# A change to a kernel

A Trainium2 kernel in Tile for eight cores. Each change is traced through the code before it is run; then its result is given, and at the end why.

## The inputs

From the reference program:

~~~python
kernel_name = 'mk_perceiver_d1_seqx_r2_4ba89f'
~~~

The reference program's inputs, by name, type and shape, before any split over the cores:

~~~text
x: bfloat16 [2, 512, 512]
ctx_1024: bfloat16 [2, 8192, 512]
L0_attn_Wq: bfloat16 [512, 512]
L0_attn_Wkv: bfloat16 [512, 128]
L0_attn_Wo: bfloat16 [512, 512]
L0_attn_norm_w: bfloat16 [512]
L0_attn_norm_b: bfloat16 [512]
L0_attn_out_norm_w: bfloat16 [512]
L0_attn_out_norm_b: bfloat16 [512]
L0_ffn_router_w: bfloat16 [8, 512]
L0_ffn_w_gate: bfloat16 [8, 1024, 512]
L0_ffn_w_up: bfloat16 [8, 1024, 512]
L0_ffn_w_down: bfloat16 [8, 512, 1024]
~~~

## The kernel

This version passes the check below.

~~~python
import concourse.bass as bass
from concourse import mybir
F32 = mybir.dt.float32
F16 = mybir.dt.float16
BF16 = mybir.dt.bfloat16
U32 = mybir.dt.uint32
ACT = mybir.ActivationFunctionType
ALU = mybir.AluOpType
AX = mybir.AxisListType
GROUPS = [list(range(8))]
EPS = 1e-5
NF = 8
def input_shard_spec():
    al = ("core_a", "core_b", "hbm")
    return {
        "ctx_1024": (None, al, None),
        "L0_ffn_w_gate": (None, al, None),
        "L0_ffn_w_up": (None, al, None),
        "L0_ffn_w_down": (None, None, al),
    }
def kernel(tc, ins, outs):
    nc = tc.nc
    x, ctx = ins["x"], ins["ctx_1024"]
    out = outs[0]
    pe, dve, act, pool = nc.tensor, nc.vector, nc.scalar, nc.gpsimd
    with (
        tc.sbuf_pool(name="cst", bufs=1) as cst,
        tc.sbuf_pool(name="wk", bufs=2) as wk,
        tc.sbuf_pool(name="sm", bufs=2) as sm,
        tc.psum_pool(name="ps", bufs=1) as ps,
    ):
        def G():
            return ps.tile([128, 512], F32, name="g", bufs=3)
        def PO():
            return ps.tile([128, 512], F32, name="po", bufs=2)
        def RT(shape=(128, 512), dt=F32):
            return ps.tile(list(shape), dt, name="r", bufs=2)
        def MT(shape=(128, 512), dt=F32):
            return ps.tile(list(shape), dt, name="m", bufs=1)
        xn = [cst.tile([128, 4, 512], BF16, name=f"xn{b}") for b in range(2)]
        cn = [[cst.tile([128, 4, 512], BF16, name=f"cn{b}{c}") for c in range(2)] for b in range(2)]
        ctxT = [[cst.tile([128, 4, 512], BF16, name=f"ctxT{c}" if b == 0 else f"ctxT1{c}") for c in range(2)] for b in range(2)]
        for k in range(4):
            nc.sync.dma_start(out=xn[0][:, k, :], in_=x[0, k * 128:(k + 1) * 128, :])
        def load_ctxT(b, c):
            nc.sync.dma_start_transpose(out=ctxT[b][c][:], in_=ctx[b, c * 512:(c + 1) * 512, :])
        def load_cn(b, c):
            nc.sync.dma_start(out=cn[b][c][:],
                              in_=ctx[b, c * 512:(c + 1) * 512, :].rearrange("(k p) d -> p k d", p=128))
        for c in range(2):
            load_ctxT(0, c)
            load_cn(0, c)
        load_ctxT(1, 0)
        load_ctxT(1, 1)
        warm = cst.tile([128, 512], BF16, name="warm")
        dve.memset(warm[:], 0.0)
        idb = cst.tile([128, 128], BF16, name="idb")
        idf = cst.tile([128, 128], F32, name="idf")
        for t in (idb, idf):
            pool.memset(t[:], 1.0)
            pool.affine_select(out=t[:], in_=t[:], compare_op=ALU.is_equal, fill=0.0, base=0,
                               pattern=[[-1, 128]], channel_multiplier=1)
        mhalf = cst.tile([128, 4], F32, name="mhalf")
        pool.memset(mhalf[:], -0.5)
        idh = cst.tile([128, 128], F16, name="idh")
        pool.tensor_copy(out=idh[:], in_=idf[:])
        onesf = cst.tile([128, 128], F32, name="onesf")
        pool.memset(onesf[:], 1.0)
        onesh = cst.tile([64, 128], F16, name="onesh")
        pool.memset(onesh[:], 1.0)
        nw = cst.tile([128, 4], F32, name="nw")
        nb = cst.tile([128, 4], F32, name="nb")
        rwT = cst.tile([128, 4, 8], F32, name="rwT")
        csr = cst.tile([128, 8], F32, name="csr")
        def warmup(n):
            t = G()
            for i in range(n):
                pe.matmul(t[:], warm[:, 0:128], warm[:], start=True, stop=True)
        def stats(src, eps1, mul, n):
            st = sm.tile([64, 6], F32, name="st" + n)
            dve.bn_stats(out=st[:], in_=src)
            mv = sm.tile([64, 2], F32, name="mv" + n)
            dve.bn_aggr(out=mv[:], in_=st[:])
            r = sm.tile([64, 1], F32, name="r" + n)
            dve.tensor_scalar(out=r[:], in0=mv[:, 1:2], scalar1=mul, scalar2=eps1, op0=ALU.mult, op1=ALU.add)
            pool.tensor_tensor(out=r[:], in0=r[:], in1=mhalf[0:64, 0:1], op=ALU.pow)
            return mv, r
        recv = [cst.tile([128, 4, 512], F32, name=f"recv{b}") for b in range(2)]
        kva = [cst.tile([68, 4, 8, 16], F16, name=f"kva{b}") for b in range(2)]
        vv = [cst.tile([128, 4, 64], F16, name=f"vv{b}") for b in range(2)]
        hsa = [cst.tile([128, 8, 4, 64], BF16, name=f"hsa{b}") for b in range(2)]
        wba = [recv[b][:].rearrange("p a f -> p (a f)").bitcast(F16)
               .rearrange("p (r e t) -> p r e t", r=8, e=8) for b in range(2)]
        yr = [[cst.tile([128, 8, 2, 64], BF16, name=f"yr{b}{i}") for i in range(2)] for b in range(2)]
        fa = [[hsa[b][64 * i:64 * i + 64].rearrange("p r k t -> p r (k t)") for i in range(2)] for b in range(2)]
        ones_col = cst.tile([128, 1], F16, name="ones_col")
        pool.memset(ones_col[:], 1.0)
        for b in range(2):
            pool.memset(kva[b][64:68], 1.0)
        shared = [t[:] for t in recv + vv + hsa + yr[0] + yr[1]] + [t[0:64] for t in kva]
        xT = [cst.tile([128, 4, 512], BF16, name="xT", bufs=2) for b in range(2)]
        rbm = [cst.tile([128, 2, 512], F32, name=f"rbm{b}") for b in range(2)]
        def prep(b):
            for k in range(4):
                tp = (G if b == 0 else PO)() if False else ps.tile([128, 4, 128], BF16, name="r" if k % 2 else "po", bufs=2)
                for j in range(4):
                    pe.transpose(tp[:, j, :], xn[b][:, k, j * 128:(j + 1) * 128], idb[:])
                if b == 0 or k % 2 == 0:
                    act.copy(out=xT[b][:, :, k * 128:(k + 1) * 128], in_=tp[:])
                else:
                    dve.tensor_copy(out=xT[b][:, :, k * 128:(k + 1) * 128], in_=tp[:])
            mv4 = cst.tile([128, 4, 2], F32, name=f"mv4{b}")
            for k in range(4):
                st = sm.tile([128, 6], F32, name=f"sta{k}", bufs=2)
                dve.bn_stats(out=st[:], in_=xn[b][:, k, :])
                dve.bn_aggr(out=mv4[:, k, :], in_=st[:])
            rm = cst.tile([128, 4, 2], F32, name=f"rm{b}")
            dve.tensor_scalar(out=rm[:, :, 0], in0=mv4[:, :, 1], scalar1=EPS, scalar2=None, op0=ALU.add)
            pool.tensor_tensor(out=rm[:, :, 0], in0=rm[:, :, 0], in1=mhalf[:], op=ALU.pow)
            dve.tensor_tensor(out=rm[:, :, 1], in0=mv4[:, :, 0], in1=rm[:, :, 0], op=ALU.mult)
            for s in range(2):
                dg = wk.tile([128, 4, 128], F32, name="dg", bufs=1)
                (dve if b == 0 else pool).tensor_tensor(
                    out=dg[:], in0=idf[:].unsqueeze(1).broadcast_to((128, 4, 128)),
                    in1=rm[:, :, s].unsqueeze(2).broadcast_to((128, 4, 128)), op=ALU.mult)
                pb = ps.tile([128, 512], F32, name="r", bufs=2)
                pe.matmul(pb[:], onesf[:], dg[:].rearrange("p a b -> p (a b)"), start=True, stop=True)
                (act.copy if s else dve.tensor_copy)(out=rbm[b][:, s, :], in_=pb[:])
        def small_transposes():
            tp = MT((128, 2, 4), BF16)
            for i, nme in enumerate(("norm_w", "norm_b")):
                pe.transpose(tp[:, i, :], rows[nme][:], idb[:4, :4])
            dve.tensor_copy(out=nw[:], in_=tp[:, 0, :])
            dve.tensor_copy(out=nb[:], in_=tp[:, 1, :])
            tp = MT((128, 4, 8), BF16)
            for k in range(4):
                pe.transpose(tp[:, k, :], rw[:, k * 128:(k + 1) * 128], idb[:8, :8])
            dve.tensor_copy(out=rwT[:], in_=tp[:])
            pc = MT((128, 8))
            for k in range(4):
                pe.matmul(pc[:], onesf[:], rwT[:, k, :], start=(k == 0), stop=(k == 3))
            dve.tensor_copy(out=csr[:], in_=pc[:])
        def weight_transposes():
            n_ = 0
            for n in ("gate", "up", "down"):
                for e in range(8):
                    tp = ps.tile([128, 4, 128], BF16, name="g", bufs=3)
                    src = wnat[n, e // 4]
                    for j in range(4):
                        pe.transpose(tp[:, j, :], src[:, e % 4, j * 128:(j + 1) * 128], idb[:])
                    if n == "down":
                        o = wdT[e // 4][:, e % 4, :].rearrange("p (j f) -> p j f", j=4)
                    else:
                        o = (wgT if n == "gate" else wuT)[:, :, e * 128:(e + 1) * 128]
                    act.copy(out=o, in_=tp[:]) if n_ % 2 else dve.tensor_copy(out=o, in_=tp[:])
                    n_ += 1
        def gemms(cc, b, sems):
            hT = cst.tile([128, NF, 512], F16, name="hT", bufs=2)
            cs = cst.tile([128, NF], F32, name=f"cs{b}")
            po = {}
            def gemm2(k, f):
                if f == 0:
                    po[k] = PO()
                pe.matmul(po[k][:], hT[:, f, k * 128:(k + 1) * 128], cn[b][f // 4][:, f % 4, :], start=(f == 0), stop=(f == NF - 1))
            def send(k):
                pt = wk.tile([128, 512], F32, name=f"pt{k}", bufs=1)
                dve.scalar_tensor_tensor(out=pt[:], in0=xn[b][:, k, :], scalar=0.125, in1=po[k][:], op0=ALU.mult, op1=ALU.add)
                inc = cc.remote_dma_broadcast_einops(
                    recv[b][:, k, :], pt[:], remote_sem=sems[k], rearrange="R (S p) f -> S (R p) f")
                cc.wait_inc(sems[k], inc, acquire=[recv[b][:, k, :]])
            LAG = 3
            for f in range(NF):
                pg = G()
                for k in range(4):
                    pe.matmul(pg[:], ctxT[b][f // 4][:, k, (f % 4) * 128:(f % 4 + 1) * 128], xT[b][:, k, :],
                              start=(k == 0), stop=(k == 3))
                scr = wk.tile([128, 512], BF16, name="scr", bufs=2)
                act.activation(out=scr[:], in_=cn[b][f // 4][:, f % 4, :], func=ACT.Copy, scale=-1.0, accum_out=cs[:, f:f + 1])
                u = wk.tile([128, 512], F32, name="u", bufs=4)
                dve.tensor_tensor(out=u[:], in0=pg[:], in1=rbm[b][:, 0, :], op=ALU.mult)
                xx = wk.tile([128, 512], F16, name="xx", bufs=4)
                dve.scalar_tensor_tensor(out=xx[:], in0=rbm[b][:, 1, :], scalar=cs[:, f:f + 1], in1=u[:], op0=ALU.mult, op1=ALU.add)
                g = wk.tile([128, 512], F16, name="g", bufs=4)
                act.activation(out=g[:], in_=xx[:], func=ACT.Gelu_apprx_tanh)
                pool.tensor_tensor(out=hT[:, f, :], in0=g[:], in1=xx[:], op=ALU.mult)
                if f >= LAG:
                    for k in range(2):
                        gemm2(k, f - LAG)
            for k in range(2):
                for f in range(NF - LAG, NF):
                    gemm2(k, f)
                send(k)
            for k in range(2, 4):
                for f in range(NF):
                    gemm2(k, f)
                send(k)
        x2 = [cst.tile([64, 512], F32, name=f"x2{b}") for b in range(2)]
        def attention(cc, b, sems):
            nmd = cst.tile([128, 4, 4], F16, name=f"nmd{b}")
            pool.memset(nmd[:], 0.0)
            x1p = MT((64, 512))
            for k in range(4):
                pe.matmul(x1p[:], sel[:, k].rearrange("p a c -> p (a c)"), recv[b][:, k, :], start=(k == 0), stop=(k == 3))
            mv, r = stats(x1p[:], EPS * EPS, 1.0 + EPS, f"b{b}")
            z0 = wk.tile([64, 512], F16, name="z0", bufs=1)
            dve.tensor_scalar(out=z0[:], in0=x1p[:], scalar1=mv[:, 0:1], scalar2=r[:], op0=ALU.subtract, op1=ALU.mult)
            x1 = wk.tile([64, 512], F32, name="x1", bufs=1)
            act.copy(out=x1[:], in_=x1p[:])
            xb = wk.tile([64, 512], F32, name="xb", bufs=1)
            pool.tensor_tensor(out=xb[:], in0=x1[:], in1=onb[:], op=ALU.add)
            zT = wk.tile([128, 4, 64], F16, name="zT", bufs=1)
            tz = RT((128, 4, 64), F16)
            for k in range(4):
                pe.transpose(tz[:, k, :], z0[:, k * 128:(k + 1) * 128], idh[0:64, 0:64])
            for k in range(4):
                if k % 2 == 0:
                    dve.tensor_scalar(out=zT[:, k, :], in0=tz[:, k, :], scalar1=nw[:, k:k + 1], scalar2=nb[:, k:k + 1],
                                      op0=ALU.mult, op1=ALU.add)
                else:
                    act.activation(out=zT[:, k, :], in_=tz[:, k, :], func=ACT.Identity, scale=nw[:, k:k + 1],
                                   bias=nb[:, k:k + 1])
            pk = MT((64, 2, 64))
            for k in range(4):
                pe.matmul(pk[:, 0, :], wkv[:, k, 0:64], zT[:, k, :], start=(k == 0), stop=(k == 3))
            for k in range(4):
                pe.matmul(pk[:, 1, :], zT[:, k, :], wkv[:, k, 64:128], start=(k == 0), stop=(k == 3))
            kk = wk.tile([64, 64], F16, name="kk", bufs=1)
            act.copy(out=kk[:], in_=pk[:, 0, :])
            vk = wk.tile([64, 64], F16, name="vk", bufs=1)
            dve.tensor_copy(out=vk[:], in_=pk[:, 1, :])
            i0 = cc.remote_dma_broadcast_einops(kva[b][0:64], kk[:].rearrange("p (j t) -> p j t", j=4), remote_sem=sems[0], repeat="R p j t -> S p j R t")
            cc.wait_inc(sems[0], i0, acquire=[kva[b][0:64]])
            i1 = cc.remote_dma_broadcast_einops(vv[b][:], vk[:].rearrange_multi_partition("(j p) f -> j p f", j=4), remote_sem=sems[1],
                                                repeat="R j p f -> S (R p) j f")
            cc.wait_inc(sems[1], i1, acquire=[vv[b][:]])
            qTa = cst.tile([68, 8, 64], F16, name=f"qTa{b}")
            pq = RT((128, 4, 64))
            for c in range(4):
                for k in range(4):
                    pe.matmul(pq[:, c, :], wq[:, k, c * 128:(c + 1) * 128], zT[:, k, :], start=(k == 0), stop=(k == 3))
            dve.tensor_scalar(out=qTa[0:64, 0::2, :], in0=pq[0:64], scalar1=0.125, scalar2=None, op0=ALU.mult)
            act.activation(out=qTa[0:64, 1::2, :], in_=pq[64:128], func=ACT.Copy, scale=0.125)
            for hp in range(4):
                s = RT()
                pe.matmul(s[:], qTa[0:64, 2 * hp:2 * hp + 2, :].rearrange("p a t -> p (a t)"),
                          kva[b][0:64].rearrange("p j r t -> p (j r t)"), start=True, stop=True)
                dve.tensor_reduce(out=nmd[:, hp, hp:hp + 1], in_=s[:], axis=AX.X, op=ALU.max, negate=True)
            nmT = MT((4, 4, 128))
            for hp in range(4):
                pe.matmul(nmT[:, hp, :], nmd[:, hp, :], idh[:], start=True, stop=True)
            act.copy(out=qTa[64:68].rearrange("p (c a) t -> p c (a t)", c=4), in_=nmT[:])
            pav = MT((128, 4, 65))
            for j in range(4):
                st = RT()
                pe.matmul(st[:], kva[b][:, j].rearrange("p r t -> p (r t)"),
                          qTa[:].rearrange("p h t -> p (h t)"), start=True, stop=True)
                p = wk.tile([128, 512], F16, name="p", bufs=4)
                act.activation(out=p[:], in_=st[:], func=ACT.Exp)
                for hp in range(4):
                    pe.matmul(pav[:, hp, 0:64], p[:, hp * 128:(hp + 1) * 128], vv[b][:, j, :],
                              start=(j == 0 and hp == 0), stop=False, skip_group_check=True)
                    pe.matmul(pav[:, hp, 64:65], p[:, hp * 128:(hp + 1) * 128], ones_col[:],
                              start=False, stop=(j == 3 and hp == 3), skip_group_check=True)
            rl = sm.tile([128, 4], F32, name="rl")
            dve.reciprocal(out=rl[:], in_=pav[:, :, 64])
            on = wk.tile([128, 4, 64], F16, name="on", bufs=1)
            dve.tensor_tensor(out=on[:], in0=pav[:, :, 0:64], in1=rl[:].unsqueeze(2).broadcast_to((128, 4, 64)), op=ALU.mult)
            to = RT((64, 4, 128), F16)
            for hp in range(4):
                pe.transpose(to[:, hp, :], on[:, hp, :], idh[:])
            oT = wk.tile([128, 4, 64], F16, name="oT", bufs=1)
            dve.tensor_copy(out=oT[0:64], in_=to[:, :, 0:64])
            act.copy(out=oT[64:128], in_=to[:, :, 64:128])
            po = RT((64, 512))
            for c in range(4):
                pe.matmul(po[:], oT[:, c, :], wo[:, c, :], start=(c == 0), stop=(c == 3))
            mv, r = stats(po[:], EPS, 1.0, f"c{b}")
            t = wk.tile([64, 512], F32, name="t", bufs=1)
            dve.scalar_tensor_tensor(out=t[:], in0=po[:], scalar=mv[:, 0:1], in1=onw[:], op0=ALU.subtract, op1=ALU.mult)
            dve.scalar_tensor_tensor(out=x2[b][:], in0=t[:], scalar=r[:], in1=xb[:], op0=ALU.mult, op1=ALU.add)
        def router(cc, b, sems):
            th = MT((128, 4, 64))
            for k in range(4):
                pe.transpose(th[:, k, :], x2[b][:, k * 128:(k + 1) * 128], idf[0:64, 0:64])
            mv, r = stats(x2[b][:], EPS, 1.0, f"d{b}")
            hs = wk.tile([64, 512], BF16, name="hs", bufs=1)
            dve.tensor_scalar(out=hs[:], in0=x2[b][:], scalar1=mv[:, 0:1], scalar2=r[:], op0=ALU.subtract, op1=ALU.mult)
            x2T = wk.tile([128, 4, 64], F32, name="x2T", bufs=1)
            act.copy(out=x2T[:], in_=th[:])
            tb = RT((128, 4, 64), BF16)
            for k in range(4):
                pe.transpose(tb[:, k, :], hs[:, k * 128:(k + 1) * 128], idb[0:64, 0:64])
            hsb = wk.tile([128, 4, 64], BF16, name="hsb", bufs=1)
            act.copy(out=hsb[:], in_=tb[:])
            i0 = cc.remote_dma_broadcast_einops(hsa[b][:], hsb[:], remote_sem=sems[0], repeat="R p k t -> S p R k t")
            cc.wait_inc(sems[0], i0, acquire=[hsa[b][:]])
            pl = MT((64, 8))
            for k in range(4):
                pe.matmul(pl[:], x2T[:, k, :], rwT[:, k, :], start=(k == 0), stop=(k == 3))
            lg = sm.tile([64, 8], F32, name="lg")
            dve.scalar_tensor_tensor(out=lg[:], in0=csr[0:64], scalar=mv[:, 0:1], in1=pl[:], op0=ALU.mult, op1=ALU.subtract)
            dve.tensor_scalar(out=lg[:], in0=lg[:], scalar1=r[:], scalar2=-1.0, op0=ALU.mult, op1=ALU.mult)
            top = sm.tile([64, 8], F32, name="top")
            dve.max(out=top[:], in_=lg[:])
            ix = sm.tile([64, 8], U32, name="ix")
            dve.max_index(out=ix[:], in_max=top[:], in_values=lg[:])
            ixf = sm.tile([64, 2], F32, name="ixf")
            dve.tensor_copy(out=ixf[:], in_=ix[:, 0:2])
            S28 = (64, 2, 8)
            lg2 = lg[:].unsqueeze(1).broadcast_to(S28)
            tm2 = top[:, 0:2].unsqueeze(2).broadcast_to(S28)
            oh = sm.tile([64, 2, 8], F32, name="oh")
            dve.tensor_tensor(out=oh[:], in0=iota8[0:64].unsqueeze(1).broadcast_to(S28),
                              in1=ixf[:].unsqueeze(2).broadcast_to(S28), op=ALU.is_equal)
            d = sm.tile([64, 2, 8], F32, name="d")
            dve.tensor_tensor(out=d[:], in0=lg2, in1=tm2, op=ALU.subtract)
            e = sm.tile([64, 2, 8], F32, name="e")
            dve.tensor_scalar(out=e[:], in0=d[:], scalar1=0.0, scalar2=None, op0=ALU.min)
            act.activation(out=e[:], in_=e[:], func=ACT.Exp)
            fa_ = sm.tile([64, 2, 8], F32, name="fa_")
            dve.scalar_tensor_tensor(out=fa_[:], in0=lg2, scalar=-1.0, in1=tm2, op0=ALU.mult, op1=ALU.max)
            kp = sm.tile([64, 2, 8], F32, name="kp")
            dve.scalar_tensor_tensor(out=kp[:], in0=fa_[:], scalar=-0.02, in1=d[:], op0=ALU.mult, op1=ALU.is_le)
            dve.scalar_tensor_tensor(out=kp[:, 1], in0=oh[:, 0], scalar=1.0, in1=kp[:, 1], op0=ALU.is_lt, op1=ALU.mult)
            dve.tensor_tensor(out=e[:], in0=e[:], in1=kp[:], op=ALU.mult)
            sg = sm.tile([64, 2], F32, name="sg")
            dve.tensor_reduce(out=sg[:], in_=e[:], axis=AX.X, op=ALU.add)
            dve.tensor_scalar(out=sg[:], in0=sg[:], scalar1=2.0, scalar2=None, op0=ALU.mult)
            dve.reciprocal(out=sg[:], in_=sg[:])
            W = sm.tile([64, 8], F32, name="W")
            dve.tensor_scalar(out=W[:], in0=oh[:, 0], scalar1=sg[:, 0:1], scalar2=None, op0=ALU.mult)
            dve.scalar_tensor_tensor(out=W[:], in0=oh[:, 1], scalar=sg[:, 1:2], in1=W[:], op0=ALU.mult, op1=ALU.add)
            dw = wk.tile([64, 8, 64], F16, name="dw", bufs=1)
            dve.tensor_tensor(out=dw[:], in0=idh[0:64, 0:64].unsqueeze(1).broadcast_to((64, 8, 64)),
                              in1=W[:].unsqueeze(2).broadcast_to((64, 8, 64)), op=ALU.mult)
            pw = RT()
            pe.matmul(pw[:], onesh[:], dw[:].rearrange("p e t -> p (e t)"), start=True, stop=True)
            wb = wk.tile([128, 8, 64], F16, name="wb", bufs=1)
            act.copy(out=wb[:].rearrange("p e t -> p (e t)"), in_=pw[:])
            i1 = cc.remote_dma_broadcast_einops(wba[b], wb[:], remote_sem=sems[1], repeat="R p e t -> S p R e t")
            cc.wait_inc(sems[1], i1, acquire=[wba[b]])
        def moe(cc, b, sems):
            ha = cst.tile([128, 8, 512], BF16, name="hT", bufs=2)
            for e in range(8):
                pg, pu = G(), PO()
                for w_, p_ in ((wgT, pg), (wuT, pu)):
                    for k in range(4):
                        pe.matmul(p_[:].rearrange("p (r t) -> p r t", r=8), w_[:, k, e * 128:(e + 1) * 128],
                                  hsa[b][:, :, k, :], start=(k == 0), stop=(k == 3))
                th = wk.tile([128, 512], F32, name="th", bufs=2)
                act.activation(out=th[:], in_=pg[:], func=ACT.Tanh, scale=0.5)
                a = wk.tile([128, 512], F32, name="u", bufs=4)
                dve.scalar_tensor_tensor(out=a[:], in0=th[:], scalar=1.0, in1=pg[:], op0=ALU.add, op1=ALU.mult)
                m = wk.tile([128, 512], F32, name="m", bufs=2)
                dve.tensor_tensor(out=m[:], in0=a[:], in1=pu[:], op=ALU.mult)
                pool.tensor_tensor(out=ha[:, e, :].rearrange("p (r t) -> p r t", r=8), in0=m[:].rearrange("p (r t) -> p r t", r=8),
                                   in1=wba[b][:, :, e, :], op=ALU.mult)
            for i in range(2):
                ys = wk.tile([128, 8, 2, 64], BF16, name=f"ys{i}", bufs=1)
                for jj in range(2):
                    j = 2 * i + jj
                    py = (PO if j % 2 == 0 else G)()
                    for e in range(8):
                        pe.matmul(py[:], wdT[e // 4][:, e % 4, j * 128:(j + 1) * 128], ha[:, e, :], start=(e == 0), stop=(e == 7))
                    act.copy(out=ys[:, :, jj, :], in_=py[:].rearrange("p (r t) -> p r t", r=8))
                inc = cc.remote_dma_broadcast_einops(yr[b][i][:], ys[:], remote_sem=sems[i], rearrange="R p S j t -> S p R j t")
                cc.wait_inc(sems[i], inc, acquire=[yr[b][i][:]])
        ov = out.rearrange("b (k r i) d -> b k i r d", k=4, r=8)
        def home(cc, b, sems):
            for i in range(2):
                pz = RT((64, 256))
                for jj in range(2):
                    for R in range(8):
                        pe.matmul(pz[:, jj * 128:(jj + 1) * 128], yr[b][i][:, R, jj, :], idb[:], start=(R == 0), stop=(R == 7),
                                  skip_group_check=True)
                fo = wk.tile([64, 256], BF16, name=f"fo{i}", bufs=1)
                c_ = slice(i * 256, (i + 1) * 256)
                dve.tensor_tensor(out=fo[:], in0=pz[:], in1=x2[b][:, c_], op=ALU.add)
                inc = cc.remote_dma_broadcast_einops(fa[b][i], fo[:], remote_sem=sems[i], repeat="R p f -> S p R f")
                cc.wait_inc(sems[i], inc, acquire=[fa[b][i]])
                for k in range(4):
                    (nc.sync if k % 2 == 0 else nc.scalar).dma_start(out=ov[b, k][:, :, c_], in_=fa[b][i][k * 16:(k + 1) * 16])
        with tc.collective(replica_groups=GROUPS, shared_outs=shared, sems=24) as cc:
            S = list(cc.sems)
            for k in range(4):
                nc.sync.dma_start(out=xn[1][:, k, :], in_=x[1, k * 128:(k + 1) * 128, :])
            load_cn(1, 0)
            load_cn(1, 1)
            rows = {}
            for i, n in enumerate(["norm_w", "norm_b"]):
                t = cst.tile([4, 128], BF16, name=n + "r")
                nc.sync.dma_start(out=t[:], in_=ins["L0_attn_" + n].rearrange("(k p) -> k p", p=128))
                rows[n] = t
            rw = cst.tile([8, 512], BF16, name="rw")
            nc.sync.dma_start(out=rw[:], in_=ins["L0_ffn_router_w"][:, :])
            wkv = cst.tile([128, 4, 128], BF16, name="wkv")
            nc.sync.dma_start(out=wkv[:], in_=ins["L0_attn_Wkv"].rearrange("(k p) d -> p k d", p=128))
            wq = cst.tile([128, 4, 512], BF16, name="wq")
            nc.sync.dma_start(out=wq[:], in_=ins["L0_attn_Wq"].rearrange("(k p) d -> p k d", p=128))
            onw = cst.tile([64, 512], BF16, name="onw")
            nc.sync.dma_start(out=onw[:], in_=ins["L0_attn_out_norm_w"].rearrange("(o d) -> o d", o=1).broadcast_to((64, 512)))
            onb = cst.tile([64, 512], BF16, name="onb")
            nc.sync.dma_start(out=onb[:], in_=ins["L0_attn_out_norm_b"].rearrange("(o d) -> o d", o=1).broadcast_to((64, 512)))
            wo = cst.tile([128, 4, 512], BF16, name="wo")
            nc.sync.dma_start(out=wo[:], in_=ins["L0_attn_Wo"].rearrange("(k p) d -> p k d", p=128))
            warmup(5)
            prep(0)
            sel = cst.tile([128, 4, 4, 16], F32, name="sel")
            pool.memset(sel[:], 0.0)
            selm = cst.tile([128, 16], F32, name="selm")
            dve.tensor_reduce(out=selm[:], in_=idf[:].rearrange("p (r i) -> p i r", r=8), axis=AX.X, op=ALU.add)
            for k in range(4):
                pool.tensor_copy(out=sel[:, k, k, :], in_=selm[:])
            iota8 = cst.tile([128, 8], F32, name="iota8")
            pool.iota(iota8[:], pattern=[[1, 8]], base=0, channel_multiplier=0, allow_small_or_imprecise_dtypes=True)
            gemms(cc, 0, S[0:4])
            prep(1)
            small_transposes()
            attention(cc, 0, S[4:6])
            wnat = {}
            for n, tags in (("gate", ("ctxT0", "ctxT1")), ("up", ("cn00", "cn01")), ("down", ("xn0", "rbm0"))):
                for c in range(2):
                    t = cst.tile([128, 4, 512], BF16, name=tags[c])
                    for e in range(4):
                        w_ = ins["L0_ffn_w_" + n][c * 4 + e]
                        if n == "down":
                            nc.sync.dma_start(out=t[:, e, :].rearrange("p (j f) -> p j f", j=4),
                                              in_=w_.rearrange("(j p) f -> p j f", p=128))
                        else:
                            nc.sync.dma_start(out=t[:, e, :], in_=w_)
                    wnat[n, c] = t
            gemms(cc, 1, S[6:10])
            wdT = [cst.tile([128, 4, 512], BF16, name="xT", bufs=2) for i in range(2)]
            wgT = cst.tile([128, 4, 1024], BF16, name="wgT")
            wuT = cst.tile([128, 4, 1024], BF16, name="wuT")
            weight_transposes()
            with tc.high_priority():
                router(cc, 0, S[10:12])
            attention(cc, 1, S[12:14])
            router(cc, 1, S[14:16])
            moe(cc, 0, S[16:18])
            home(cc, 0, S[18:20])
            moe(cc, 1, S[20:22])
            home(cc, 1, S[22:24])
~~~

## The check

Each version is built for the chip and then run in the instruction-level simulator with its race detector on. The run must end, and the outputs must be finite and agree with the reference within bounds. A version can fail by a data race, a semaphore race, a deadlock, NaN or inf, wrong values, a read of memory that it has not written, or a refusal by the build. The simulator fills memory that was never written with NaN and refuses most reads of bytes that still belong to an earlier tile. Tile gives a tile its slot at its first write; tiles of one tag take their slots in the order in which the code first writes them, while other ready work may be reordered; a deadlock over slots is found when the kernel is built.

## Change 1, to the kernel above

~~~diff
--- before.py
+++ after.py
@@ -60,13 +60,11 @@
             pool.memset(t[:], 1.0)
             pool.affine_select(out=t[:], in_=t[:], compare_op=ALU.is_equal, fill=0.0, base=0,
                                pattern=[[-1, 128]], channel_multiplier=1)
-        mhalf = cst.tile([128, 4], F32, name="mhalf")
-        pool.memset(mhalf[:], -0.5)
         idh = cst.tile([128, 128], F16, name="idh")
         pool.tensor_copy(out=idh[:], in_=idf[:])
         onesf = cst.tile([128, 128], F32, name="onesf")
         pool.memset(onesf[:], 1.0)
-        onesh = cst.tile([64, 128], F16, name="onesh")
+        onesh = cst.tile([128, 128], F16, name="onesh")
         pool.memset(onesh[:], 1.0)
         nw = cst.tile([128, 4], F32, name="nw")
         nb = cst.tile([128, 4], F32, name="nb")
@@ -82,8 +80,10 @@
             mv = sm.tile([64, 2], F32, name="mv" + n)
             dve.bn_aggr(out=mv[:], in_=st[:])
             r = sm.tile([64, 1], F32, name="r" + n)
-            dve.tensor_scalar(out=r[:], in0=mv[:, 1:2], scalar1=mul, scalar2=eps1, op0=ALU.mult, op1=ALU.add)
-            pool.tensor_tensor(out=r[:], in0=r[:], in1=mhalf[0:64, 0:1], op=ALU.pow)
+            if mul != 1.0:
+                dve.tensor_scalar(out=r[:], in0=mv[:, 1:2], scalar1=mul, scalar2=None, op0=ALU.mult)
+            dve.tensor_scalar(out=r[:], in0=r[:] if mul != 1.0 else mv[:, 1:2], scalar1=eps1, scalar2=-0.5,
+                              op0=ALU.add, op1=ALU.pow)
             return mv, r
         recv = [cst.tile([128, 4, 512], F32, name=f"recv{b}") for b in range(2)]
         kva = [cst.tile([68, 4, 8, 16], F16, name=f"kva{b}") for b in range(2)]
@@ -100,32 +100,50 @@
         shared = [t[:] for t in recv + vv + hsa + yr[0] + yr[1]] + [t[0:64] for t in kva]
         xT = [cst.tile([128, 4, 512], BF16, name="xT", bufs=2) for b in range(2)]
         rbm = [cst.tile([128, 2, 512], F32, name=f"rbm{b}") for b in range(2)]
-        def prep(b):
-            for k in range(4):
-                tp = (G if b == 0 else PO)() if False else ps.tile([128, 4, 128], BF16, name="r" if k % 2 else "po", bufs=2)
-                for j in range(4):
-                    pe.transpose(tp[:, j, :], xn[b][:, k, j * 128:(j + 1) * 128], idb[:])
-                if b == 0 or k % 2 == 0:
-                    act.copy(out=xT[b][:, :, k * 128:(k + 1) * 128], in_=tp[:])
-                else:
-                    dve.tensor_copy(out=xT[b][:, :, k * 128:(k + 1) * 128], in_=tp[:])
+        def prep_x(b, k):
+            tp = ps.tile([128, 4, 128], BF16, name="r" if k % 2 else "po", bufs=2)
+            for j in range(4):
+                pe.transpose(tp[:, j, :], xn[b][:, k, j * 128:(j + 1) * 128], idb[:])
+            act.copy(out=xT[b][:, :, k * 128:(k + 1) * 128], in_=tp[:])
+        def prep_stats(b, rm):
             mv4 = cst.tile([128, 4, 2], F32, name=f"mv4{b}")
             for k in range(4):
                 st = sm.tile([128, 6], F32, name=f"sta{k}", bufs=2)
                 dve.bn_stats(out=st[:], in_=xn[b][:, k, :])
                 dve.bn_aggr(out=mv4[:, k, :], in_=st[:])
-            rm = cst.tile([128, 4, 2], F32, name=f"rm{b}")
-            dve.tensor_scalar(out=rm[:, :, 0], in0=mv4[:, :, 1], scalar1=EPS, scalar2=None, op0=ALU.add)
-            pool.tensor_tensor(out=rm[:, :, 0], in0=rm[:, :, 0], in1=mhalf[:], op=ALU.pow)
-            dve.tensor_tensor(out=rm[:, :, 1], in0=mv4[:, :, 0], in1=rm[:, :, 0], op=ALU.mult)
+            rf = cst.tile([128, 2, 4], F32, name=f"rf{b}")
+            dve.tensor_scalar(out=rf[:, 0, :], in0=mv4[:, :, 1], scalar1=EPS, scalar2=-0.5, op0=ALU.add, op1=ALU.pow)
+            dve.tensor_tensor(out=rf[:, 1, :], in0=mv4[:, :, 0], in1=rf[:, 0, :], op=ALU.mult)
+            dve.tensor_copy(out=rm[:, 0], in_=rf[:])
+            dve.tensor_tensor(out=rm[:, 1], in0=rf[:], in1=rm[:, 0], op=ALU.subtract)
+        def prep_diag(b, rm, s):
+            dg = []
+            for i in range(2):
+                t = wk.tile([128, 4, 128], F16, name="dg", bufs=4)
+                dve.tensor_tensor(out=t[:], in0=idh[:].unsqueeze(1).broadcast_to((128, 4, 128)),
+                                  in1=rm[:, i, s, :].unsqueeze(2).broadcast_to((128, 4, 128)), op=ALU.mult)
+                dg.append(t)
+            return dg
+        def prep_bc(b, s, dg):
+            pb = ps.tile([128, 512], F32, name="r", bufs=2)
+            for i in range(2):
+                pe.matmul(pb[:], onesh[:], dg[i][:].rearrange("p a b -> p (a b)"), start=(i == 0), stop=(i == 1))
+            (act.copy if s else dve.tensor_copy)(out=rbm[b][:, s, :], in_=pb[:])
+        def rm_tile(b):
+            return cst.tile([128, 2, 2, 4], F16, name=f"rm{b}")
+        def prep1():
+            rm = rm_tile(1)
+            prep_x(1, 0)
+            prep_x(1, 1)
+            yield 1
+            prep_x(1, 2)
+            prep_x(1, 3)
+            prep_stats(1, rm)
+            dg = [prep_diag(1, rm, s) for s in range(2)]
+            yield 8
             for s in range(2):
-                dg = wk.tile([128, 4, 128], F32, name="dg", bufs=1)
-                (dve if b == 0 else pool).tensor_tensor(
-                    out=dg[:], in0=idf[:].unsqueeze(1).broadcast_to((128, 4, 128)),
-                    in1=rm[:, :, s].unsqueeze(2).broadcast_to((128, 4, 128)), op=ALU.mult)
-                pb = ps.tile([128, 512], F32, name="r", bufs=2)
-                pe.matmul(pb[:], onesf[:], dg[:].rearrange("p a b -> p (a b)"), start=True, stop=True)
-                (act.copy if s else dve.tensor_copy)(out=rbm[b][:, s, :], in_=pb[:])
+                prep_bc(1, s, dg[s])
+            yield 0
         def small_transposes():
             tp = MT((128, 2, 4), BF16)
             for i, nme in enumerate(("norm_w", "norm_b")):
@@ -154,10 +172,12 @@
                         o = (wgT if n == "gate" else wuT)[:, :, e * 128:(e + 1) * 128]
                     act.copy(out=o, in_=tp[:]) if n_ % 2 else dve.tensor_copy(out=o, in_=tp[:])
                     n_ += 1
+                    yield
         def gemms(cc, b, sems):
             hT = cst.tile([128, NF, 512], F16, name="hT", bufs=2)
             cs = cst.tile([128, NF], F32, name=f"cs{b}")
             po = {}
+            later = []
             def gemm2(k, f):
                 if f == 0:
                     po[k] = PO()
@@ -174,33 +194,46 @@
                 for k in range(4):
                     pe.matmul(pg[:], ctxT[b][f // 4][:, k, (f % 4) * 128:(f % 4 + 1) * 128], xT[b][:, k, :],
                               start=(k == 0), stop=(k == 3))
+                    if k == 1:
+                        yield
                 scr = wk.tile([128, 512], BF16, name="scr", bufs=2)
                 act.activation(out=scr[:], in_=cn[b][f // 4][:, f % 4, :], func=ACT.Copy, scale=-1.0, accum_out=cs[:, f:f + 1])
+                if b == 0 and f == 1:
+                    for s in range(2):
+                        prep_bc(0, s, dg0[s])
                 u = wk.tile([128, 512], F32, name="u", bufs=4)
-                dve.tensor_tensor(out=u[:], in0=pg[:], in1=rbm[b][:, 0, :], op=ALU.mult)
                 xx = wk.tile([128, 512], F16, name="xx", bufs=4)
-                dve.scalar_tensor_tensor(out=xx[:], in0=rbm[b][:, 1, :], scalar=cs[:, f:f + 1], in1=u[:], op0=ALU.mult, op1=ALU.add)
                 g = wk.tile([128, 512], F16, name="g", bufs=4)
-                act.activation(out=g[:], in_=xx[:], func=ACT.Gelu_apprx_tanh)
-                pool.tensor_tensor(out=hT[:, f, :], in0=g[:], in1=xx[:], op=ALU.mult)
+                later.append((f, pg, u, xx, g))
+                if b == 1 or f >= 1:
+                    for (f_, pg_, u_, xx_, g_) in later:
+                        dve.tensor_tensor(out=u_[:], in0=pg_[:], in1=rbm[b][:, 0, :], op=ALU.mult)
+                        dve.scalar_tensor_tensor(out=xx_[:], in0=rbm[b][:, 1, :], scalar=cs[:, f_:f_ + 1], in1=u_[:],
+                                                 op0=ALU.mult, op1=ALU.add)
+                        act.activation(out=g_[:], in_=xx_[:], func=ACT.Gelu_apprx_tanh)
+                        pool.tensor_tensor(out=hT[:, f_, :], in0=g_[:], in1=xx_[:], op=ALU.mult)
+                    later.clear()
+                yield
                 if f >= LAG:
                     for k in range(2):
                         gemm2(k, f - LAG)
-            for k in range(2):
-                for f in range(NF - LAG, NF):
-                    gemm2(k, f)
-                send(k)
-            for k in range(2, 4):
-                for f in range(NF):
-                    gemm2(k, f)
-                send(k)
+                    yield
+            rest = [(k, f) for k in range(2) for f in range(NF - LAG, NF)] + [(k, f) for k in range(2, 4) for f in range(NF)]
+            for i, (k, f) in enumerate(rest):
+                gemm2(k, f)
+                if f == NF - 1:
+                    send(k)
+                if i % 2 == 1:
+                    yield
         x2 = [cst.tile([64, 512], F32, name=f"x2{b}") for b in range(2)]
         def attention(cc, b, sems):
             nmd = cst.tile([128, 4, 4], F16, name=f"nmd{b}")
             pool.memset(nmd[:], 0.0)
-            x1p = MT((64, 512))
+            x1p = MT((64, 512)) if b == 0 else ps.tile([64, 512], F32, name="po", bufs=2)
             for k in range(4):
                 pe.matmul(x1p[:], sel[:, k].rearrange("p a c -> p (a c)"), recv[b][:, k, :], start=(k == 0), stop=(k == 3))
+                if k >= 1 and k < 3:
+                    yield SUMGAP[b][k - 1]
             mv, r = stats(x1p[:], EPS * EPS, 1.0 + EPS, f"b{b}")
             z0 = wk.tile([64, 512], F16, name="z0", bufs=1)
             dve.tensor_scalar(out=z0[:], in0=x1p[:], scalar1=mv[:, 0:1], scalar2=r[:], op0=ALU.subtract, op1=ALU.mult)
@@ -209,6 +242,7 @@
             xb = wk.tile([64, 512], F32, name="xb", bufs=1)
             pool.tensor_tensor(out=xb[:], in0=x1[:], in1=onb[:], op=ALU.add)
             zT = wk.tile([128, 4, 64], F16, name="zT", bufs=1)
+            yield 4
             tz = RT((128, 4, 64), F16)
             for k in range(4):
                 pe.transpose(tz[:, k, :], z0[:, k * 128:(k + 1) * 128], idh[0:64, 0:64])
@@ -219,6 +253,7 @@
                 else:
                     act.activation(out=zT[:, k, :], in_=tz[:, k, :], func=ACT.Identity, scale=nw[:, k:k + 1],
                                    bias=nb[:, k:k + 1])
+            yield 2
             pk = MT((64, 2, 64))
             for k in range(4):
                 pe.matmul(pk[:, 0, :], wkv[:, k, 0:64], zT[:, k, :], start=(k == 0), stop=(k == 3))
@@ -240,37 +275,58 @@
                     pe.matmul(pq[:, c, :], wq[:, k, c * 128:(c + 1) * 128], zT[:, k, :], start=(k == 0), stop=(k == 3))
             dve.tensor_scalar(out=qTa[0:64, 0::2, :], in0=pq[0:64], scalar1=0.125, scalar2=None, op0=ALU.mult)
             act.activation(out=qTa[0:64, 1::2, :], in_=pq[64:128], func=ACT.Copy, scale=0.125)
+            yield 5
             for hp in range(4):
+                if hp == 2:
+                    yield 2
                 s = RT()
                 pe.matmul(s[:], qTa[0:64, 2 * hp:2 * hp + 2, :].rearrange("p a t -> p (a t)"),
                           kva[b][0:64].rearrange("p j r t -> p (j r t)"), start=True, stop=True)
                 dve.tensor_reduce(out=nmd[:, hp, hp:hp + 1], in_=s[:], axis=AX.X, op=ALU.max, negate=True)
+            yield 3
             nmT = MT((4, 4, 128))
             for hp in range(4):
                 pe.matmul(nmT[:, hp, :], nmd[:, hp, :], idh[:], start=True, stop=True)
             act.copy(out=qTa[64:68].rearrange("p (c a) t -> p c (a t)", c=4), in_=nmT[:])
+            yield 2
             pav = MT((128, 4, 65))
-            for j in range(4):
+            pj = []
+            def scores(j):
                 st = RT()
                 pe.matmul(st[:], kva[b][:, j].rearrange("p r t -> p (r t)"),
                           qTa[:].rearrange("p h t -> p (h t)"), start=True, stop=True)
                 p = wk.tile([128, 512], F16, name="p", bufs=4)
                 act.activation(out=p[:], in_=st[:], func=ACT.Exp)
+                pj.append(p)
+            def av(j):
                 for hp in range(4):
-                    pe.matmul(pav[:, hp, 0:64], p[:, hp * 128:(hp + 1) * 128], vv[b][:, j, :],
+                    pe.matmul(pav[:, hp, 0:64], pj[j][:, hp * 128:(hp + 1) * 128], vv[b][:, j, :],
                               start=(j == 0 and hp == 0), stop=False, skip_group_check=True)
-                    pe.matmul(pav[:, hp, 64:65], p[:, hp * 128:(hp + 1) * 128], ones_col[:],
+                    pe.matmul(pav[:, hp, 64:65], pj[j][:, hp * 128:(hp + 1) * 128], ones_col[:],
                               start=False, stop=(j == 3 and hp == 3), skip_group_check=True)
+            scores(0)
+            scores(1)
+            yield 2
+            scores(2)
+            scores(3)
+            av(0)
+            yield 2
+            av(1)
+            av(2)
+            yield 1
+            av(3)
             rl = sm.tile([128, 4], F32, name="rl")
             dve.reciprocal(out=rl[:], in_=pav[:, :, 64])
             on = wk.tile([128, 4, 64], F16, name="on", bufs=1)
             dve.tensor_tensor(out=on[:], in0=pav[:, :, 0:64], in1=rl[:].unsqueeze(2).broadcast_to((128, 4, 64)), op=ALU.mult)
+            yield 2
             to = RT((64, 4, 128), F16)
             for hp in range(4):
                 pe.transpose(to[:, hp, :], on[:, hp, :], idh[:])
             oT = wk.tile([128, 4, 64], F16, name="oT", bufs=1)
             dve.tensor_copy(out=oT[0:64], in_=to[:, :, 0:64])
             act.copy(out=oT[64:128], in_=to[:, :, 64:128])
+            yield 2
             po = RT((64, 512))
             for c in range(4):
                 pe.matmul(po[:], oT[:, c, :], wo[:, c, :], start=(c == 0), stop=(c == 3))
@@ -278,6 +334,7 @@
             t = wk.tile([64, 512], F32, name="t", bufs=1)
             dve.scalar_tensor_tensor(out=t[:], in0=po[:], scalar=mv[:, 0:1], in1=onw[:], op0=ALU.subtract, op1=ALU.mult)
             dve.scalar_tensor_tensor(out=x2[b][:], in0=t[:], scalar=r[:], in1=xb[:], op0=ALU.mult, op1=ALU.add)
+            yield 4
         def router(cc, b, sems):
             th = MT((128, 4, 64))
             for k in range(4):
@@ -287,6 +344,7 @@
             dve.tensor_scalar(out=hs[:], in0=x2[b][:], scalar1=mv[:, 0:1], scalar2=r[:], op0=ALU.subtract, op1=ALU.mult)
             x2T = wk.tile([128, 4, 64], F32, name="x2T", bufs=1)
             act.copy(out=x2T[:], in_=th[:])
+            yield 3
             tb = RT((128, 4, 64), BF16)
             for k in range(4):
                 pe.transpose(tb[:, k, :], hs[:, k * 128:(k + 1) * 128], idb[0:64, 0:64])
@@ -333,12 +391,14 @@
             dw = wk.tile([64, 8, 64], F16, name="dw", bufs=1)
             dve.tensor_tensor(out=dw[:], in0=idh[0:64, 0:64].unsqueeze(1).broadcast_to((64, 8, 64)),
                               in1=W[:].unsqueeze(2).broadcast_to((64, 8, 64)), op=ALU.mult)
+            yield 5
             pw = RT()
-            pe.matmul(pw[:], onesh[:], dw[:].rearrange("p e t -> p (e t)"), start=True, stop=True)
+            pe.matmul(pw[:], onesh[0:64, :], dw[:].rearrange("p e t -> p (e t)"), start=True, stop=True)
             wb = wk.tile([128, 8, 64], F16, name="wb", bufs=1)
             act.copy(out=wb[:].rearrange("p e t -> p (e t)"), in_=pw[:])
             i1 = cc.remote_dma_broadcast_einops(wba[b], wb[:], remote_sem=sems[1], repeat="R p e t -> S p R e t")
             cc.wait_inc(sems[1], i1, acquire=[wba[b]])
+            yield 0
         def moe(cc, b, sems):
             ha = cst.tile([128, 8, 512], BF16, name="hT", bufs=2)
             for e in range(8):
@@ -347,6 +407,8 @@
                     for k in range(4):
                         pe.matmul(p_[:].rearrange("p (r t) -> p r t", r=8), w_[:, k, e * 128:(e + 1) * 128],
                                   hsa[b][:, :, k, :], start=(k == 0), stop=(k == 3))
+                        if k % 2:
+                            yield
                 th = wk.tile([128, 512], F32, name="th", bufs=2)
                 act.activation(out=th[:], in_=pg[:], func=ACT.Tanh, scale=0.5)
                 a = wk.tile([128, 512], F32, name="u", bufs=4)
@@ -357,17 +419,26 @@
                                    in1=wba[b][:, :, e, :], op=ALU.mult)
             for i in range(2):
                 ys = wk.tile([128, 8, 2, 64], BF16, name=f"ys{i}", bufs=1)
-                for jj in range(2):
+                py = [PO(), G()]
+                def down(jj, e):
                     j = 2 * i + jj
-                    py = (PO if j % 2 == 0 else G)()
-                    for e in range(8):
-                        pe.matmul(py[:], wdT[e // 4][:, e % 4, j * 128:(j + 1) * 128], ha[:, e, :], start=(e == 0), stop=(e == 7))
-                    act.copy(out=ys[:, :, jj, :], in_=py[:].rearrange("p (r t) -> p r t", r=8))
-                inc = cc.remote_dma_broadcast_einops(yr[b][i][:], ys[:], remote_sem=sems[i], rearrange="R p S j t -> S p R j t")
-                cc.wait_inc(sems[i], inc, acquire=[yr[b][i][:]])
+                    pe.matmul(py[jj][:], wdT[e // 4][:, e % 4, j * 128:(j + 1) * 128], ha[:, e, :], start=(e == 0), stop=(e == 7))
+                order = [(0, e) for e in range(8)] + [(1, e) for e in range(8)]
+                if i == 0:
+                    order = [(0, e) for e in range(7)] + [(1, e) for e in range(7)] + [(0, 7), (1, 7)]
+                for n_, (jj, e) in enumerate(order):
+                    down(jj, e)
+                    if e == 7:
+                        act.copy(out=ys[:, :, jj, :], in_=py[jj][:].rearrange("p (r t) -> p r t", r=8))
+                    if n_ == 15:
+                        inc = cc.remote_dma_broadcast_einops(yr[b][i][:], ys[:], remote_sem=sems[i], rearrange="R p S j t -> S p R j t")
+                        cc.wait_inc(sems[i], inc, acquire=[yr[b][i][:]])
+                    if n_ % 2:
+                        yield
         ov = out.rearrange("b (k r i) d -> b k i r d", k=4, r=8)
         def home(cc, b, sems):
             for i in range(2):
+                yield 8 if i == 0 else 6
                 pz = RT((64, 256))
                 for jj in range(2):
                     for R in range(8):
@@ -379,7 +450,7 @@
                 inc = cc.remote_dma_broadcast_einops(fa[b][i], fo[:], remote_sem=sems[i], repeat="R p f -> S p R f")
                 cc.wait_inc(sems[i], inc, acquire=[fa[b][i]])
                 for k in range(4):
-                    (nc.sync if k % 2 == 0 else nc.scalar).dma_start(out=ov[b, k][:, :, c_], in_=fa[b][i][k * 16:(k + 1) * 16])
+                    (nc.sync if k % 2 == 0 or b == 0 else nc.scalar).dma_start(out=ov[b, k][:, :, c_], in_=fa[b][i][k * 16:(k + 1) * 16])
         with tc.collective(replica_groups=GROUPS, shared_outs=shared, sems=24) as cc:
             S = list(cc.sems)
             for k in range(4):
@@ -403,8 +474,6 @@
             nc.sync.dma_start(out=onb[:], in_=ins["L0_attn_out_norm_b"].rearrange("(o d) -> o d", o=1).broadcast_to((64, 512)))
             wo = cst.tile([128, 4, 512], BF16, name="wo")
             nc.sync.dma_start(out=wo[:], in_=ins["L0_attn_Wo"].rearrange("(k p) d -> p k d", p=128))
-            warmup(5)
-            prep(0)
             sel = cst.tile([128, 4, 4, 16], F32, name="sel")
             pool.memset(sel[:], 0.0)
             selm = cst.tile([128, 16], F32, name="selm")
@@ -413,32 +482,48 @@
                 pool.tensor_copy(out=sel[:, k, k, :], in_=selm[:])
             iota8 = cst.tile([128, 8], F32, name="iota8")
             pool.iota(iota8[:], pattern=[[1, 8]], base=0, channel_multiplier=0, allow_small_or_imprecise_dtypes=True)
-            gemms(cc, 0, S[0:4])
-            prep(1)
-            small_transposes()
-            attention(cc, 0, S[4:6])
-            wnat = {}
-            for n, tags in (("gate", ("ctxT0", "ctxT1")), ("up", ("cn00", "cn01")), ("down", ("xn0", "rbm0"))):
-                for c in range(2):
-                    t = cst.tile([128, 4, 512], BF16, name=tags[c])
-                    for e in range(4):
-                        w_ = ins["L0_ffn_w_" + n][c * 4 + e]
-                        if n == "down":
-                            nc.sync.dma_start(out=t[:, e, :].rearrange("p (j f) -> p j f", j=4),
-                                              in_=w_.rearrange("(j p) f -> p j f", p=128))
-                        else:
-                            nc.sync.dma_start(out=t[:, e, :], in_=w_)
-                    wnat[n, c] = t
-            gemms(cc, 1, S[6:10])
-            wdT = [cst.tile([128, 4, 512], BF16, name="xT", bufs=2) for i in range(2)]
-            wgT = cst.tile([128, 4, 1024], BF16, name="wgT")
-            wuT = cst.tile([128, 4, 1024], BF16, name="wuT")
-            weight_transposes()
-            with tc.high_priority():
-                router(cc, 0, S[10:12])
-            attention(cc, 1, S[12:14])
-            router(cc, 1, S[14:16])
-            moe(cc, 0, S[16:18])
-            home(cc, 0, S[18:20])
-            moe(cc, 1, S[20:22])
-            home(cc, 1, S[22:24])
+            def run(main, side=None, cnt=0, flush=False):
+                for _ in main:
+                    cnt -= 1
+                    while side is not None and cnt <= 0:
+                        cnt = next(side, 1 << 30)
+                if flush:
+                    for _ in side:
+                        pass
+                return cnt
+            def both(*gens):
+                for g in gens:
+                    yield from g
+            SUMGAP = [[2, 3], [1, 1]]
+            with tc.manual_schedule():
+                warmup(5)
+                rm0 = rm_tile(0)
+                for k in range(4):
+                    prep_x(0, k)
+                prep_stats(0, rm0)
+                dg0 = [prep_diag(0, rm0, s) for s in range(2)]
+                run(gemms(cc, 0, S[0:4]), prep1(), 20)
+                small_transposes()
+                wnat = {}
+                for n, tags in (("gate", ("ctxT0", "ctxT1")), ("up", ("cn00", "cn01")), ("down", ("xn0", "rbm0"))):
+                    for c in range(2):
+                        t = cst.tile([128, 4, 512], BF16, name=tags[c])
+                        for e in range(4):
+                            w_ = ins["L0_ffn_w_" + n][c * 4 + e]
+                            if n == "down":
+                                nc.sync.dma_start(out=t[:, e, :].rearrange("p (j f) -> p j f", j=4),
+                                                  in_=w_.rearrange("(j p) f -> p j f", p=128))
+                            else:
+                                nc.sync.dma_start(out=t[:, e, :], in_=w_)
+                        wnat[n, c] = t
+                a0 = both(attention(cc, 0, S[4:6]), router(cc, 0, S[10:12]))
+                left = run(gemms(cc, 1, S[6:10]), a0, 3)
+                wdT = [cst.tile([128, 4, 512], BF16, name="xT", bufs=2) for i in range(2)]
+                wgT = cst.tile([128, 4, 1024], BF16, name="wgT")
+                wuT = cst.tile([128, 4, 1024], BF16, name="wuT")
+                run(weight_transposes(), a0, left, flush=True)
+                a1 = both(attention(cc, 1, S[12:14]), router(cc, 1, S[14:16]))
+                run(moe(cc, 0, S[16:18]), a1, 0, flush=True)
+                h0 = home(cc, 0, S[18:20])
+                run(moe(cc, 1, S[20:22]), h0, 0, flush=True)
+                run(home(cc, 1, S[22:24]))
~~~

### Trace

**Step 1. Hunks in order.**
- `mhalf` goes. `onesh` grows to 128 partitions. `stats` computes its pow on the Vector engine.
- `prep` splits into `prep_x` (PSUM tags "po" for even k, "r" for odd k), `prep_stats`, `prep_diag` (F16 `dg`, bufs 4), `prep_bc` (tag "r") and the generator `prep1`.
- `weight_transposes`, `gemms`, `attention`, `router`, `moe` and `home` become generators. `gemms` defers the first trip's vector work through `later` and calls `prep_bc(0, ...)` at f = 1.
- `attention` for b = 1 takes `x1p` from tag "po". The scores and AV matmuls are split.
- `moe` orders its down matmuls by a list. `home` stores batch 0 on one queue.
- The driver gets `run`, `both`, `SUMGAP` and `tc.manual_schedule()`. Prep, gemms, attention and the weight transposes are interleaved by yield counts.

**Step 2. Is any use of `mhalf` left?** Its two readers were the two pool pow calls, and both are replaced by `op0=ALU.add, op1=ALU.pow` with `scalar2=-0.5`. For `mul != 1.0`, r is first written from `mv[:, 1:2]` and then read in place, so r = (mul·var + eps1)^-0.5 as before. No reader is left.

**Step 3. Are the F16 broadcasts sound?** `rm[:, 0]` is `rf` rounded to F16, and `rm[:, 1]` is the remainder `rf - rm[:, 0]`. Two matmuls with `onesh` (start at i = 0, stop at i = 1) add both in fp32. The remainder restores most of the lost bits. `rm` is [128, 2, 2, 4] and is indexed `rm[:, i, s, :]`, which is [128, 4], as `prep_diag` needs. The router now reads `onesh[0:64, :]`, 64 partitions against `dw`'s 64. These shapes agree.

**Step 4. Do four `dg` slots suffice?** `dg0` holds 2 × 2 = 4 tiles, all written before `gemms(cc, 0)`. They are read by `prep_bc(0, s, dg0[s])` at f = 1. `prep1` writes its four tiles much later. At f = 1 `rbm[0]` is also written before the `later` loop reads it, and `pg` for f = 0 and f = 1 takes two of the three "g" banks. Nothing stalls there. The name `dg0` is assigned in the kernel's scope before the generator runs.

**Step 5. When does `prep1` start inside `gemms(cc, 0)`?** The call is `run(gemms(cc, 0, S[0:4]), prep1(), 20)`. In `run`, each yield of main does `cnt -= 1`, and the side starts once `cnt <= 0`, hence after yield 20. The yields of gemms are as follows.
- f = 0, 1, 2: one at `if k == 1`, one after `later`. That gives yields 1 to 6.
- f = 3: yields 7, 8, and 9 after `gemm2(0, 0)` and `gemm2(1, 0)`.
- f = 4: 10 to 12. f = 5: 13 to 15. f = 6: 16 to 18, after `gemm2(k, 3)`.
- f = 7: 19 at k = 1, 20 after the vector work, 21 after `gemm2(k, 4)`.
- The rest list has 6 + 16 = 22 matmuls with a yield after each second one: yields 22 to 32.

So `prep1` starts after yield 20, in trip f = 7, before `gemm2(0, 4)`.

**Step 6. Which "po" slots are free at that point?** `PO()` is `name="po", bufs=2`. `po[0]` and `po[1]` were first written at f = 3 by `gemm2(0, 0)` and `gemm2(1, 0)`, so both slots are theirs. The earlier users, `prep_x(0, 0)` and `prep_x(0, 2)`, have finished with their copies. At yield 20, `po[0]` has accumulated f = 0..3, and f = 4..7 are still to come. Its last reader is `send(0)`, whose `scalar_tensor_tensor` reads `po[k][:]` once `gemm2(0, 7)` has run. That is rest entry i = 2, just before yield 23. `po[1]` ends with entry i = 5, just before yield 24.

`prep1` first calls `prep_x(1, 0)`. There `ps.tile([128, 4, 128], BF16, name="r" if k % 2 else "po", bufs=2)` with k = 0 picks "po". Its first write, `pe.transpose(tp[:, 0, :], ...)`, needs a third slot of a tag that has two.

**Step 7. Can the transpose get its slot later?** It must wait until `po[0]` or `po[1]` is released. The release of `po[0]` needs `send(0)`, which needs `gemm2(0, 4)` to `gemm2(0, 7)`. All four run on the Tensor engine, and the code issues them after the transpose. If the engine keeps program order, the transpose waits for matmuls queued behind itself.

Could these matmuls be moved ahead? With ordinary scheduling other ready work may be reordered, and `gemm2(0, 4)` is ready, so the cycle would dissolve. The block is under `with tc.manual_schedule():`, however, and the hand-counted yields make sense only if the written order is issued. The body of that context is not printed. On the chip, the Trainium skill's TensorE page says the queue reorders only by pulling LDWEIGHTS ahead; the MATMULs stay in program order, and a transpose is a MATMUL. So no hardware reordering opens the cycle.

**Step 8. Does the next trip change this?** `prep1` yields 1, so at yield 21 `prep_x(1, 2)` asks for yet another "po" tile, still before `send(0)`. The first wait is therefore not the only one. `yield 8` would then place `prep_bc` after yield 29, before 32, so the generator would finish if it could start. The tag "r" is no issue here, since gemms has no "r" tile after f = 1.

**Step 9. The remaining interleavings, briefly.** `attention(cc, 0)` beside `gemms(cc, 1)` uses only "m" and "r", which gemms does not touch when b = 1. Its scores write two "r" tiles at a time, freed by the Exp. `p` has four slots for j = 0..3. Beside `moe(cc, 0)`, `x1p` takes one "po" slot after yield 1. Its third matmul comes at yield 2 and its fourth at yield 3, with `pu` of e = 0 in the other slot. `pu` of e = 1 follows after `x1p` is read, and no PE work behind it is needed. `home` uses "r" beside moe's "g" and "po". In the down list, `(0, 7)` and `(1, 7)` close the groups of two different banks. Nothing there blocks.

**Step 10. The weight loads ahead of `gemms(cc, 1)`.** They reuse `ctxT0`, `ctxT1`, `cn00`, `cn01`, `xn0` and `rbm0`, all last read in `gemms(cc, 0)`, which precedes them in the code. This order is closed.

**Step 11. Weighing.** The arithmetic and the later interleavings hold. The one fault found is the third live tile of tag "po" at yield 20, with both slots held by accumulators whose closing matmuls are issued after it on the same engine. Given that `tc.manual_schedule()` keeps the written order, this is a cycle on every run, and the build would find it as a deadlock over slots. The doubt left is whether that context still lets ready matmuls move ahead. The forecast is a deadlock.

Verdict before the run: it deadlocks (chance of passing: 13 in 100).

### Result

The version was refused by the build.

~~~text
ValueError: Not enough space for pool "sm" with 2.4375 kb per partition, max_allocated=0 in MemoryType.SB. There was 1.6875 kb per partition left
Pool allocated at kernel.py:29
~~~

## Trying a fix

The message says pool "sm" needs 2.4375 kb (2496 bytes) per partition and finds 1.6875 kb (1728 bytes), 768 short. `sm` did not change; the tiles ahead of it grew. `dg` went from one F32 slot of 2048 bytes to `bufs=4` F16 slots of 1024, adding 2048; two `rf` tiles less `mhalf` add 32. A repair must free 768 bytes and keep four live diagonals. Tag "p" already has four 1024-byte slots in `wk`, first needed by `scores` after `prep1` has ended, so `dg` can use them: 4096 bytes saved. Allocation stopped before steps 5 to 7 could be tested. Their count holds: `prep_x(1, 0)` likely deadlocks on "po", so batch 1 takes "r".

~~~diff
--- before.py
+++ after.py
@@ -102,5 +102,5 @@
         rbm = [cst.tile([128, 2, 512], F32, name=f"rbm{b}") for b in range(2)]
         def prep_x(b, k):
-            tp = ps.tile([128, 4, 128], BF16, name="r" if k % 2 else "po", bufs=2)
+            tp = ps.tile([128, 4, 128], BF16, name="po" if b == 0 and k % 2 == 0 else "r", bufs=2)
             for j in range(4):
                 pe.transpose(tp[:, j, :], xn[b][:, k, j * 128:(j + 1) * 128], idb[:])
@@ -120,5 +120,5 @@
             dg = []
             for i in range(2):
-                t = wk.tile([128, 4, 128], F16, name="dg", bufs=4)
+                t = wk.tile([128, 4, 128], F16, name="p", bufs=4)
                 dve.tensor_tensor(out=t[:], in0=idh[:].unsqueeze(1).broadcast_to((128, 4, 128)),
                                   in1=rm[:, i, s, :].unsqueeze(2).broadcast_to((128, 4, 128)), op=ALU.mult)
~~~

Space should close with 3328 bytes to spare. The shared slots pass from `dg0` to the batch 1 diagonals and then to the Exp outputs, each after reads issued earlier. Batch 1's transposes wait only for copies already issued on the Scalar engine, never for later matmuls. The main risk is a fault in the new manual order, or in the Vector pow, that the refusal hid. Chance of passing: 77 in 100.

The patched version stopped with an error in the simulator.

~~~text
concourse.bass_interp.WorkerFailure: Worker process crashed during simulation: 1 (exit code 1), 3 (exit code 1), 4 (exit code 1), 5 (exit code 1), 6 (exit code 1), 7 (exit code 1), 8 (exit code 1)
Worker 1 raised NotImplementedError: DVE TensorScalarPtr wait:S[DVE_88]>=9 out=[dt.float32@rf0_247_set:[[8, 128], [1, 4]]] in=[dt.float32@mv40_234_set+1:[[8, 128], [2, 4]], 0.00001, -0.5] op0=AluOpType.add reverse0=False op1=AluOpType.pow reverse1=False apply_transpose=False is_tensor_scalar_addr=False is_scalar_tensor_tensor=False is_tensor_tensor_scan=False negate_second_output=False  update:S[DVE_88]++1 layer=timed_kernel: pow has no VectorE implementation on trn2 (neuron-cc rejects it); use GpSimd
(The other workers' errors are in this exception's `raised`, and on stderr.)
~~~

### A second try, on top of the first

The space fault is gone: the build completed and all eight workers ran. The new fault was hidden behind it. The refused instruction writes `rf0` from `mv40` with 0.00001 and -0.5, op0 add and op1 pow: the first line on `rf` in `prep_stats(0, rm0)`. The message says pow has no VectorE implementation on trn2 and must use GpSimd. Step 2 of the trace checked the algebra but not the engine. The change moved both powers to the Vector engine, so `stats` holds the same slip and would stop next. The repair gives both powers to Pool while the additions stay on Vector. The `tensor_tensor` form with `mhalf` as exponent ran in the passing kernel, so the tile returns, 32 bytes, and both places use it.

~~~diff
--- before.py
+++ after.py
@@ -61,4 +61,6 @@
             pool.affine_select(out=t[:], in_=t[:], compare_op=ALU.is_equal, fill=0.0, base=0,
                                pattern=[[-1, 128]], channel_multiplier=1)
+        mhalf = cst.tile([128, 4], F32, name="mhalf")
+        pool.memset(mhalf[:], -0.5)
         idh = cst.tile([128, 128], F16, name="idh")
         pool.tensor_copy(out=idh[:], in_=idf[:])
@@ -81,8 +83,6 @@
             dve.bn_aggr(out=mv[:], in_=st[:])
             r = sm.tile([64, 1], F32, name="r" + n)
-            if mul != 1.0:
-                dve.tensor_scalar(out=r[:], in0=mv[:, 1:2], scalar1=mul, scalar2=None, op0=ALU.mult)
-            dve.tensor_scalar(out=r[:], in0=r[:] if mul != 1.0 else mv[:, 1:2], scalar1=eps1, scalar2=-0.5,
-                              op0=ALU.add, op1=ALU.pow)
+            dve.tensor_scalar(out=r[:], in0=mv[:, 1:2], scalar1=mul, scalar2=eps1, op0=ALU.mult, op1=ALU.add)
+            pool.tensor_tensor(out=r[:], in0=r[:], in1=mhalf[0:64, 0:1], op=ALU.pow)
             return mv, r
         recv = [cst.tile([128, 4, 512], F32, name=f"recv{b}") for b in range(2)]
@@ -113,5 +113,6 @@
                 dve.bn_aggr(out=mv4[:, k, :], in_=st[:])
             rf = cst.tile([128, 2, 4], F32, name=f"rf{b}")
-            dve.tensor_scalar(out=rf[:, 0, :], in0=mv4[:, :, 1], scalar1=EPS, scalar2=-0.5, op0=ALU.add, op1=ALU.pow)
+            dve.tensor_scalar(out=rf[:, 0, :], in0=mv4[:, :, 1], scalar1=EPS, scalar2=None, op0=ALU.add)
+            pool.tensor_tensor(out=rf[:, 0, :], in0=rf[:, 0, :], in1=mhalf[:], op=ALU.pow)
             dve.tensor_tensor(out=rf[:, 1, :], in0=mv4[:, :, 0], in1=rf[:, 0, :], op=ALU.mult)
             dve.tensor_copy(out=rm[:, 0], in_=rf[:])
~~~

No pow remains on the Vector engine, and both Pool forms match operand shapes that passed before. `mhalf` takes 32 of 3328 spare bytes. Each power waits only for work written earlier, so the manual order gains no cycle. The build has already accepted the slots and the order. What remains is a race or a value error later in the run, beyond the point where the simulator stopped. Chance of passing: 86 in 100.

The patched version passed the check.

The run confirms that space, slots and powers pass together; the patched version was not run on a chip. The patch cures both faults but gives up the powers on the Vector engine. No run tested the "r" hunk alone. "all eight workers ran" goes too far: the message lists seven, without 2. "only for copies already issued on the Scalar engine" is false: `prep_x(1, 0)` takes its "r" slot after `prep_bc(0, 0)`, whose copy is `dve.tensor_copy`.

## Why change 1 failed

Two rules decide the case, and both come from the messages. The pools' per-partition sizes must fit together, and pow has no Vector engine implementation on trn2. Before the change the pool "sm" had 3808 bytes in front of it, 1312 more than it needs, and both powers ran on Pool. `rm` and `onesh` added nothing: `rm` takes 32 bytes in either form, and a 64-partition tile already reserves its bytes on all partitions.

On a chip. The build refuses this version, so no program exists and nothing reaches a chip.

The trace in hindsight. Step 4 is where the space was missed. It asked "Do four `dg` slots suffice?" and counted slots, never bytes; no step formed a space sum. Step 1 had already listed "F16 `dg`, bufs 4". Every shape is printed. With 32-byte rounding the old "cst" sums to 149376 and "wk" to 59648; with "sm" that is 211520 of the roughly 208 KiB (212992) that the SBUF page of the Trainium skill calls usable. Adding 2080 gives 213600, which is 608 over. The message's shortage implies 160 more bytes taken elsewhere, which the printed code does not explain.

Step 2 asked only whether a reader of `mhalf` was left and whether the algebra held. It did not ask whether the Vector engine can compute the power.

Step 11 built its forecast on "The one fault found", a deadlock over slots. The runs showed two other faults. The yield counts of steps 5 to 8 hold on recount, but whether the third "po" tile deadlocks is not shown: no run kept it once the space was mended, and the body of `tc.manual_schedule()` is not printed. The patched version keeps the `prep_x` tiles of batch 1 off that tag.

To carry over. When a change raises `bufs` on a tile or adds tiles in a kernel with many resident buffers, add up all SBUF pools in bytes per partition, with rounding, against the usable size. A dtype of half the width does not pay for four times the slots. When an operation moves to another engine, check that the engine has it as well as that the algebra is unchanged.
